# MoE start-up rework: the first two token tiles turned on TensorE, the expert bias rows loaded during attention, and tile-table register loads regrouped

A Trainium2 kernel in raw Bass, reviewed for correctness before it was run.

## The reference

~~~python
import numpy as np
import jax
import jax.numpy as jnp
def _softmax(x, axis=-1):
    return jax.nn.softmax(x, axis=axis)
def _gelu(x):
    return jax.nn.gelu(x, approximate=True)
def _silu(x):
    return jax.nn.silu(x)
def _sigmoid(x):
    return jax.nn.sigmoid(x)
def _layernorm(x, axis=-1, eps=1e-05):
    m = jnp.mean(x, axis=axis, keepdims=True)
    v = jnp.var(x, axis=axis, keepdims=True)
    return (x - m) / jnp.sqrt(v + eps)
def _scatter_add(tgt, idx, src, axis=0):
    return tgt.at[idx].add(src)
def _segment_sum(src, seg, n):
    return jax.ops.segment_sum(src, seg, n)
kernel_name = 'mk_flamingo_gated_d1_seqx_r4_b667d5'
def setup_inputs(seed: int=0):
    np.random.seed(seed)
    _w = jnp.asarray
    def _rec_inputs():
        import jax
        import jax.numpy as jnp
        _rk = jax.random.key(seed)
        x = -0.0003929 + 0.9999 * jax.random.normal(jax.random.fold_in(_rk, 1), (4, 512, 256), jnp.float32)
        _lenS = 512 - jax.random.randint(jax.random.fold_in(_rk, 7), (4,), 0, max(1, 512 // 4) + 1, jnp.int32)
        _lenS2 = 1601 - jax.random.randint(jax.random.fold_in(_rk, 8), (4,), 0, max(1, 1601 // 4) + 1, jnp.int32)
        _ctx_1024P = jax.random.normal(jax.random.fold_in(_rk, 11), (4, 16, 256), jnp.float32)
        _ctx_1024c = jax.random.dirichlet(jax.random.fold_in(_rk, 511), 0.3 * jnp.ones((16,), jnp.float32), (4, 1601))
        _ctx_1024t = jnp.einsum('bsk,bkd->bsd', _ctx_1024c, _ctx_1024P)
        _ctx_1024t = _ctx_1024t * jax.lax.rsqrt(jnp.mean(jnp.square(_ctx_1024t)) + 1e-12) * 0.953939
        ctx_1024 = -0.000514642 + 1.00011 * (_ctx_1024t + 0.3 * jax.random.normal(jax.random.fold_in(_rk, 611), (4, 1601, 256), jnp.float32))
        itok_BxS_0_511 = jax.random.randint(jax.random.fold_in(_rk, 12), (4, 512), 0, 128, jnp.int32)
        _g = jax.random.normal(jax.random.fold_in(_rk, 9001), (2, 1), jnp.float32)
        _g = jnp.sign(_g) * jnp.maximum(jnp.abs(_g), 1.0) + (_g == 0) * 1.0
        g_xattn = _g[0]
        g_ffn = _g[1]
        return (x, ctx_1024, itok_BxS_0_511, g_xattn, g_ffn)
    x, ctx_1024, itok_BxS_0_511, g_xattn, g_ffn = _rec_inputs()
    def _L0_xattn_setup():
        import jax, jax.numpy as jnp
        import numpy as np
        Q_DIM = 256
        KV_DIM = 256
        D_ATTN = 256
        N_HEADS = 16
        HDIM = D_ATTN // N_HEADS
        LOOKBACK = 3
        KW = LOOKBACK + 1
        SCALE = HDIM ** (-0.5)
        B, LQ, LKV = (4, 1024, 128)
        def _split_heads(x):
            b, l, _ = x.shape
            return x.reshape(b, l, N_HEADS, HDIM).transpose(0, 2, 1, 3)
        key = jax.random.key(seed)
        ks = jax.random.split(key, 6)
        q = jax.random.normal(ks[0], (B, LQ, Q_DIM), dtype=jnp.float32)
        kv_src = jax.random.normal(ks[1], (B, LKV, KV_DIM), dtype=jnp.float32)
        seg_id = jnp.sort(jax.random.randint(ks[2], (B, LQ), 0, LKV), axis=-1)
        Wq = jax.random.normal(ks[3], (D_ATTN, Q_DIM), dtype=jnp.float32) * Q_DIM ** (-0.5)
        Wkv = jax.random.normal(ks[4], (2 * D_ATTN, KV_DIM), dtype=jnp.float32) * KV_DIM ** (-0.5)
        Wo = jax.random.normal(ks[5], (Q_DIM, D_ATTN), dtype=jnp.float32) * D_ATTN ** (-0.5)
        return {'q': q, 'kv_src': kv_src, 'seg_id': seg_id, 'Wq': Wq, 'Wkv': Wkv, 'Wo': Wo}
    _L0_xattn_all = _L0_xattn_setup()
    _L0_xattn_in = {k: v for k, v in _L0_xattn_all.items() if k in ('Wq', 'Wkv', 'Wo')}
    del _L0_xattn_all
    def _L0_ffn_setup():
        import jax, jax.numpy as jnp
        import numpy as np
        TOP_K = 2
        key = jax.random.key(seed)
        ks = jax.random.split(key, 6)
        B, S, H, F, E = (4, 512, 256, 1024, 8)
        scale = 0.02
        x = jax.random.normal(ks[0], (B, S, H), dtype=jnp.float32)
        gate_w = jax.random.normal(ks[1], (E, H), dtype=jnp.float32) * scale
        w1 = jax.random.normal(ks[2], (E, H, F), dtype=jnp.float32) * scale
        b1 = jnp.zeros((E, F), dtype=jnp.float32)
        w2 = jax.random.normal(ks[3], (E, F, H), dtype=jnp.float32) * scale
        b2 = jnp.zeros((E, H), dtype=jnp.float32)
        return {'x': x, 'gate_w': gate_w, 'w1': w1, 'b1': b1, 'w2': w2, 'b2': b2}
    _L0_ffn_all = _L0_ffn_setup()
    _L0_ffn_in = {k: v for k, v in _L0_ffn_all.items() if k in ('gate_w', 'w1', 'b1', 'w2', 'b2')}
    del _L0_ffn_all
    return {'x': x, 'ctx_1024': ctx_1024, 'itok_BxS_0_511': itok_BxS_0_511, 'g_xattn': g_xattn, 'g_ffn': g_ffn, 'L0_xattn_Wq': _L0_xattn_in['Wq'], 'L0_xattn_Wkv': _L0_xattn_in['Wkv'], 'L0_xattn_Wo': _L0_xattn_in['Wo'], 'L0_ffn_gate_w': _L0_ffn_in['gate_w'], 'L0_ffn_w1': _L0_ffn_in['w1'], 'L0_ffn_b1': _L0_ffn_in['b1'], 'L0_ffn_w2': _L0_ffn_in['w2'], 'L0_ffn_b2': _L0_ffn_in['b2']}
def reference(x, ctx_1024, itok_BxS_0_511, g_xattn, g_ffn, L0_xattn_Wq, L0_xattn_Wkv, L0_xattn_Wo, L0_ffn_gate_w, L0_ffn_w1, L0_ffn_b1, L0_ffn_w2, L0_ffn_b2):
    import jax
    import jax.numpy as jnp
    def _L0_xattn_ref(q, kv_src, seg_id, Wq, Wkv, Wo):
        import jax, jax.numpy as jnp
        import numpy as np
        Q_DIM = 256
        KV_DIM = 256
        D_ATTN = 256
        N_HEADS = 16
        HDIM = D_ATTN // N_HEADS
        LOOKBACK = 3
        KW = LOOKBACK + 1
        SCALE = HDIM ** (-0.5)
        B, LQ, LKV = (4, 1024, 128)
        def _split_heads(x):
            b, l, _ = x.shape
            return x.reshape(b, l, N_HEADS, HDIM).transpose(0, 2, 1, 3)
        b, lq, _ = q.shape
        lkv = kv_src.shape[1]
        qh = _split_heads(q @ Wq.T)
        kv = kv_src @ Wkv.T
        k, v = jnp.split(kv, 2, axis=-1)
        kh = _split_heads(k)
        vh = _split_heads(v)
        offsets = jnp.arange(KW)
        gather = seg_id[:, :, None] - offsets
        neg_mask = gather < 0
        gc = jnp.clip(gather, 0, lkv - 1)
        b_idx = jnp.arange(b)[:, None, None]
        k_sel = kh[b_idx, :, gc].transpose(0, 3, 1, 2, 4)
        v_sel = vh[b_idx, :, gc].transpose(0, 3, 1, 2, 4)
        scores = jnp.einsum('bhqd,bhqkd->bhqk', qh, k_sel) * SCALE
        neg_inf = jnp.finfo(scores.dtype).min
        scores = jnp.where(neg_mask[:, None, :, :], neg_inf, scores)
        probs = jax.nn.softmax(scores, axis=-1)
        out = jnp.einsum('bhqk,bhqkd->bhqd', probs, v_sel)
        out = out.transpose(0, 2, 1, 3).reshape(b, lq, D_ATTN)
        return out @ Wo.T
    def _L0_ffn_ref(x, gate_w, w1, b1, w2, b2):
        import jax, jax.numpy as jnp
        import numpy as np
        TOP_K = 2
        E = gate_w.shape[0]
        gate_logits = jnp.einsum('bsh,eh->bse', x, gate_w)
        gate_probs = jax.nn.softmax(gate_logits, axis=-1)
        top_v, top_i = jax.lax.top_k(gate_probs, TOP_K)
        onehot = jax.nn.one_hot(top_i, E, dtype=x.dtype)
        comb_w = jnp.einsum('bsk,bske->bse', top_v, onehot)
        out = jnp.zeros_like(x)
        for e in range(E):
            h = jax.nn.silu(jnp.einsum('bsh,hf->bsf', x, w1[e]) + b1[e])
            y = jnp.einsum('bsf,fh->bsh', h, w2[e]) + b2[e]
            out = out + y * comb_w[..., e:e + 1]
        return out
    x = x + jnp.tanh(g_xattn[0]) * _L0_xattn_ref(_layernorm(x, axis=-1), ctx_1024, itok_BxS_0_511, L0_xattn_Wq, L0_xattn_Wkv, L0_xattn_Wo)
    x = x + jnp.tanh(g_ffn[0]) * _L0_ffn_ref(_layernorm(x, axis=-1), L0_ffn_gate_w, L0_ffn_w1, L0_ffn_b1, L0_ffn_w2, L0_ffn_b2)
    return x
_drawn_inputs = setup_inputs
def setup_inputs(seed=0):
    import zlib
    import numpy as np
    out = dict(_drawn_inputs(seed))
    spreads = {'L0_ffn_b1': (0.0, 0.8), 'L0_ffn_b2': (0.0, 0.381)}
    factors = {}
    for name, (base, spread) in spreads.items():
        noise = np.random.default_rng([zlib.crc32(name.encode()), seed]).standard_normal(out[name].shape)
        drawn = base * np.exp(spread * noise) if base else spread * noise
        out[name] = jnp.asarray(drawn.astype(out[name].dtype))
    for name, factor in factors.items():
        out[name] = (out[name] * factor).astype(out[name].dtype)
    return out
~~~

## The kernel before

This version passed the check below.

Parts that the change does not touch are left out, as marked.

~~~python
from contextlib import ExitStack, nullcontext
import concourse.bass as bass
from concourse import mybir
P = 128
F32 = mybir.dt.float32
F16 = mybir.dt.float16
BF16 = mybir.dt.bfloat16
I32 = mybir.dt.int32
U8 = mybir.dt.uint8
U32 = mybir.dt.uint32
ALU = mybir.AluOpType
ACT = mybir.ActivationFunctionType
AX_X = mybir.AxisListType.X
HEADS, WIN, TOP_K = 16, 4, 2
EPS = 1e-5
MASKED = -3.0e38
X_SCALE, W_SCALE, H_SCALE = 64.0, 64.0, 4.0
W_UNSCALE = 1.0 / (H_SCALE * W_SCALE) / W_SCALE
def flamingo_layer(nc, x, ctx_in, seg, g_xattn, g_ffn, Wq, Wkv, Wo, gate_w, w1, b1, w2, b2, out):
    B, S, D = x.shape
    CTX = ctx_in.shape[1]
    E, _, F = w1.shape
    T = B * S // P
    TPB = S // P
    HD = D // HEADS
    KC = D // P
    FC = F // P
    NT = T * TOP_K + E - 1
    FULL = T * TOP_K
    N_TOK = B * S
    CHUNKS = CTX // P
    CTX_ROWS = CTX + WIN - 1
    SLOTS, HOME = 8, 4
    LATE = T - 4
    SEEN = T - 5
    UNITS = 4 * E
    UC = KC * F // 2
    assert TPB == 4 and KC == 2 and FC == 8 and T == 16 and UNITS == 2 * T and D == 256
    XD = D + E
    xd = nc.dram_tensor("tokens_split", (N_TOK, XD), F32).ap()
    kv_near = [nc.dram_tensor(f"near_rows_{b}", (P, 2 * D), F32).ap() for b in range(B)]
    kv_all = nc.dram_tensor("all_rows", (B * CTX_ROWS, 2 * D), F32).ap()
# ... lines 43 to 52 left out
    with ExitStack() as ctx:
        def sb(name, shape, dt):
            return ctx.enter_context(nc.sbuf_tensor(name, shape, dt))
        def sem(name):
            return ctx.enter_context(nc.semaphore(name))
# ... lines 58 to 60 left out
        WT = sb("WT", [P, 2, KC, D], F32)
# ... lines 62 to 199 left out
        ps = ctx.enter_context(nc.psum_tensor("ps", [P, 8, 512], F32))
# ... lines 201 to 233 left out
        block = ctx.enter_context(nc.Block())
        def wait(eng, name, value):
            if not isinstance(value, int) or value > 0:
                eng.wait_ge(s[name], value)
        def slot(u):
            c = u % SLOTS
            if c < HOME:
                return sel[:, c, :, :]
            spot = 16 + 2 * (c - HOME)
            return w_parts[:, spot:spot + 2, :, :].rearrange("p u a c -> p (u a c)").bitcast(F32)\
                .rearrange("p (j c) -> p j c", j=WIN)
        def tiles_in(t, *lags):
            return [0 <= t + lag < T for lag in lags]
        def expert_steps(step, lead, lag):
            for q in range(-lead, NT + lag):
                step(q, q % 4, lambda d: 0 <= q + d < NT)
        def turned_at(u):
            return ps_x2T[:, 0:256] if u < LATE else ps[:, 2 * (u % 2), 0:256]
        def logits_at(u):
            return ps_logit[:, 0:E] if u < LATE or u % 2 else ps[:, 1, 0:E]
        def x2T_at(u):
            return x2T[:, :, :] if u < LATE else late_x2T[:, u % 2, :, :]
        def split_at(u):
            return xsplit[:, u % 3, :] if u < T - 3 else late_split[:, u - T + 3, :]
        def norm_call(u):
            return u // 2 if u < LATE else u - LATE // 2
        def inverse(some):
            return r_rs[:, some].rearrange("p (t o) -> p t o", o=1).to_broadcast([P, some.stop - some.start, E])
        def tile_count(eng):
            return eng.value_load(tiles_i[0:1, 0:1], min_val=FULL, max_val=NT)
        def filled(eng, tiles, q):
            return eng.If(tiles > q) if q >= FULL else nullcontext()
        def turned(eng, q):
            if q == 0:
                eng.wait_ge(s["xT_ok"], 1)
            else:
                eng.wait_ge(s[f"xT_in{q % 2}"], (q + 1) // 2 * 16)
        def at(v):
            return slice(v, v + 1) if isinstance(v, int) else bass.ds(v, 1)
        def spread_mid(ap, n):
            return ap.rearrange("p (o c) -> p o c", o=1).to_broadcast([P, n, ap.shape[1]])
        def place(v):
            return w_parts[:, at(v), :, :].rearrange("p u a c -> p (u a c)").bitcast(F32)
        def part(v, a):
            return w_parts[:, at(v), a, :].rearrange("p u c -> p (u c)")
        def unit_places(eng, places, u):
            rank, j = u // 4, u % 4
            if j == 0:
                places[:] = [eng.value_load(order_i[0:1, r:r + 1], min_val=1, max_val=E) if r else 0
                             for r in (rank, rank + 1)]
            before_, own = places
            return own * 4 + (j - 2), before_ * 4 + j if j < 2 else own * 4 + (j - 4)
        def flag(eng):
            eng.wait_ge(s["seg_flag"], 1)
            return eng.value_load(general_i[0:1, 0:1], min_val=0, max_val=1)
        def weights_in(eng, t):
            e, k = t // 2, t % 2
            rows = (w1_rows, w2_rows)[k]
            n = (D, F)[k]
            dst = w_parts[:, 2 * t + 2:2 * t + 4, :, :].rearrange("p u a c -> p (u a c)").bitcast(F32)\
                .rearrange("p (k n) -> p k n", k=n // P)
            eng.dma_start(dst, rows[e * n:e * n + n, :].rearrange("(k p) n -> p k n", p=P)).then_inc(s[f"w_in{k}"], 16)
        @block.sync
        def _(sp):
# ... lines 298 to 325 left out
                sp.wait_ge(s["kv_ok"], b + 1)
                sp.dma_start(kv_near[b], kv_sb[:, b, :]).then_inc(s[f"kv_out{b}"], 16)
                if b == 0:
                    tokens_in(3)
            def step(t):
                now, added = tiles_in(t, 0, -2)
                if now and t % 2 == 0 and t < 14:
                    sp.wait_ge(s["kprod"], t + 1)
                    weights_in(sp, t // 2)
                if t == T + 1:
                    sp.wait_ge(s["aT_ps"], T)
                    weights_in(sp, 10)
                if added:
                    sp.wait_ge(s["x1_ok"], t - 1)
                    sp.dma_start(out_v[t - 2], xs[:, t - 2, :]).then_inc(s["out_in"], 16)
                if t == 13:
                    for b in range(B):
                        sp.wait_ge(s[f"kv_out{b}"], 16)
                    sp.wait_ge(s["wT_ok"], 2)
                    sp.wait_ge(s["sel_in7"], 32)
                    for u in range(11, T):
                        weights_in(sp, u)
                if 14 <= t <= T:
                    sp.wait_ge(s["aT_ps"], t - 1)
                    weights_in(sp, t - 7)
            for t in range(T + 2):
                step(t)
            sp.wait_ge(s["comb_ok"], 3)
            sp.dma_start(xd_comb[:, SEEN:T, :], r_comb[:, SEEN:T, :]).then_inc(s["comb_in"], 16)
            sp.wait_ge(s["rt"], RT_LIST)
            tiles = tile_count(sp)
            def tokens_turned(q):
                with filled(sp, tiles, q):
                    sp.wait_ge(s[f"gathered{q % 4}"], 16 * (q // 4 + 1))
                    wait(sp, "h_ps", q * 2 - 2)
                    sp.dma_start(xT[q % 2], xg16[q % 4], transpose=True).then_inc(s[f"xT_in{q % 2}"], 16)
            tokens_turned(1)
            sp.wait_ge(s["out_in"], 16 * T)
            sp.wait_ge(s["x2_ok"], T - 1)
            sp.wait_ge(s["x2_last"], 1)
            sp.dma_start(b2_rows, b2.rearrange("(o e) n -> o (e n)", o=1).to_broadcast([P, E * D])).then_inc(s["b2_in"], 16)
            for q in range(2, NT):
                tokens_turned(q)
            for n in range(3):
                sp.wait_ge(s[f"xd_out{n}"], 16 * ((T - n + 2) // 3))
            sp.wait_ge(s["comb_in"], 32)
            sp.wait_ge(s["out_in"], 16 * T)
            wait(sp, "scattered", tiles * 16)
            sp.sem_inc(s["unused"], 1)
        @block.gpsimd
        def _(pool):
            pool.memset(ident[:, :], 0.0).then_inc(s["consts"], 1)
            pool.memset(not_ahead[:, :], 0.0).then_inc(s["consts"], 1)
            pool.memset(ones16[:, :], 1.0).then_inc(s["consts"], 1)
            pool.memset(half[:, :], -0.5).then_inc(s["consts"], 1)
            pool.memset(r_go[:, :, :], 1.0).then_inc(s["consts"], 1)
            pool.memset(far_ahead[:, :], -1.0).then_inc(s["consts"], 1)
# ... lines 383 to 414 left out
            def norms(u, n):
                some, i = slice(u % 4, u % 4 + n), norm_call(u)
                wait(pool, "x2_ok", u + n - 4)
                if u < LATE:
                    pool.wait_ge(s["squared"], u + n)
# ... lines 420 to 453 left out
            def shifts(some, found):
                pool.wait_ge(s["rt"], found)
                first = r_m8[:, some, 0:1].to_broadcast([P, some.stop - some.start, E])
                pool.tensor_tensor(r_tmp[:, some, :], logit[:, some, :], first, ALU.subtract).then_inc(s["shifts_ok"], 1)
# ... lines 458 to 485 left out
            pool.wait_ge(s["rt_exp"], 2)
            pool.wait_ge(s["rt"], RT_CUM)
            late = slice(SEEN, T)
            pool.tensor_scalar(r_p[:, late, :], r_ex[:, late, :], gate2[:, 0:1], None, ALU.mult).then_inc(s["comb_ok"], 1)
            pool.wait_ge(s["comb_ok"], 1)
            pool.tensor_tensor(r_p[:, late, :], r_p[:, late, :], r_m16[:, late, :], ALU.mult).then_inc(s["comb_ok"], 1)
            pool.wait_ge(s["rt"], RT_INVERSE)
            pool.wait_ge(s["comb_ok"], 2)
            pool.tensor_tensor(r_comb[:, late, :], r_p[:, late, :], inverse(late), ALU.mult).then_inc(s["comb_ok"], 1)
            for n in range(3):
                pool.wait_ge(s[f"xd_out{n}"], 16 * ((T - n + 2) // 3))
            pool.wait_ge(s["comb_in"], 32)
            pool.wait_ge(s["rt"], RT_SLOT)
            tiles = []
            def moe(q, k, live):
                if live(1):
                    if q == -1:
                        pool.wait_ge(s["rt"], RT_LIST)
                        tiles.append(tile_count(pool))
                    with filled(pool, tiles[0] if tiles else None, q + 1):
# ... lines 506 to 509 left out
                if live(4):
                    with filled(pool, tiles[0] if tiles else None, q + 4):
                        wait(pool, "slot_w_ok", q + 1)
                        pool.indirect_dma_start(xg[k], None, xd, bass.IndirectOffsetOnAxis(slot_row[:, at(q + 4)], 0))\
                            .then_inc(s[f"gathered{k}"], 16)
                if live(-1):
                    if q == 1:
                        pool.wait_ge(s["out_in"], 16 * T)
                    with filled(pool, tiles[0] if tiles else None, q - 1):
                        wait(pool, "scattered", q * 16 - 16)
# ... lines 520 to 526 left out
        def _(act):
# ... lines 528 to 539 left out
            act.wait_ge(s["wkvT_ps"], 1)
            act.activation(WkvT[:, 0, :], ps[:, 2, :], ACT.Copy).then_inc(s["wkvT_ok0"], 1)
            general = flag(act)
            def chunk(n):
                act.wait_ge(s["g_ctxT_ps"], n + 1)
                act.activation(ctxT_g.rearrange("p k c -> p (k c)"), ps[:, 6, 0:256], ACT.Copy).then_inc(s["g_ctxT"], 1)
                act.wait_ge(s["g_kv_ps"], n + 1)
                act.activation(kv_g, ps[:, 5, :], ACT.Copy).then_inc(s["g_kv"], 1)
            with act.If(general > 0):
                with act.Fori(0, B * (CHUNKS + 1)) as n:
                    chunk(n)
            def keys_values(b):
                act.wait_ge(s["kv_ps"], b + 1)
                act.activation(kv_sb[:, b, :], kv_bank[b], ACT.Copy).then_inc(s["kv_ok"], 1)
            keys_values(0)
            def first_x(u):
                act.wait_ge(s["shift1_ok"], 1 if u < TPB else 2)
                wait(act, "xnT_ps", u - 1)
                wait(act, "squared", u - 5)
# ... lines 559 to 575 left out
            def squares(u):
                n = u % 2
                act.wait_ge(s["x1_ok"], u + 1)
                act.wait_ge(s["xnT_ps"], min(u + 5, T))
                act.activation(xn[:, n, :], xs[:, u, :], ACT.Square, scale=-float(D), bias=mv2[:, u % 4, 0:1],
                               accum_out=mv2[:, u % 4, 1:2]).then_inc(s["squared"], 1)
            def second_x(u):
# ... lines 583 to 586 left out
                act.activation(x2[:, n, :], xs[:, u, :], ACT.Identity, scale=rstd2[:, c:c + 1],
                               bias=shift2[:, c:c + 1]).then_inc(s["x2_ok"], 1)
            def first_half(u):
                if u < T - 1:
                    act.wait_ge(s["x2_ok"], u + 1)
                else:
                    act.wait_ge(s["x2_last"], 1)
                if u < T - 3:
                    wait(act, f"xd_out{u % 3}", 16 * (u // 3))
                act.activation(split_at(u)[:, 0:D], x2[:, u % 2, :], ACT.Copy).then_inc(s["x2hi_ok"], 1)
            def token_out(u):
                act.wait_ge(s["xsplit_ok"], u + 1)
                act.dma_start(xd_v[u][:, 0:D], split_at(u).bitcast(F32)).then_inc(s[f"xd_out{u % 3}"], 16)
            def second_turned(u):
                act.wait_ge(s["x2T_ps"], u + 1)
                wait(act, "logit_ps", u if u < LATE else u - 1)
                act.activation(x2T_at(u).rearrange("p k c -> p (k c)"), turned_at(u), ACT.Copy).then_inc(s["x2T_ok"], 1)
            def logits_kept(u):
                act.wait_ge(s["logit_ps"], u + 1)
                act.activation(logit[:, u, :], logits_at(u), ACT.Copy, scale=1.0 / X_SCALE).then_inc(s["logit_ok"], 1)
            def exponentials_of(some, n):
                act.wait_ge(s["shifts_ok"], n)
                act.activation(r_ex[:, some, :], r_tmp[:, some, :], ACT.Exp).then_inc(s["rt_exp"], 1)
            first_x(0)
            act.wait_ge(s["wT_ps"], 1)
            act.activation(WqT.rearrange("p k c -> p (k c)"), ps[:, 6, :], ACT.Copy).then_inc(s["wT_ok"], 1)
            act.wait_ge(s["segt_ps"], 1)
            first_turned(0)
            first_x(1)
            act.activation(WoT.rearrange("p k c -> p (k c)"), ps[:, 7, :], ACT.Copy).then_inc(s["wT_ok"], 1)
            act.wait_ge(s["ctxT_ps"], 2)
            act.activation(ctxT[:, 1:3, :, :].rearrange("p b k c -> p (b k c)"), ps[:, 3, :], ACT.Copy)\
# ... lines 619 to 628 left out
            act.activation(gateT[:, :, :].rearrange("p k c -> p (k c)"), ps[:, 3, 0:KC * E], ACT.Copy)\
                .then_inc(s["small_T"], 1)
            act.activation(b1T[:, :], ps[:, 3, 64:64 + E * FC], ACT.Copy).then_inc(s["small_T"], 1)
            act.wait_ge(s["small_in"], 64)
            act.activation(tanh_g[:, :], gates[:, :], ACT.Tanh).then_inc(s["gates_t"], 1)
# ... lines 634 to 681 left out
            token_out(T - 1)
            act.wait_ge(s["rt"], RT_COMB)
            act.dma_start(xd_comb[:, 0:SEEN, :], r_comb[:, 0:SEEN, :]).then_inc(s["comb_in"], 16)
            exponentials_of(slice(SEEN, T), 2)
            act.activation(var2[:, 0:1], half[:, 0:1], ACT.Silu).then_inc(s["unused"], 1)
            act.wait_ge(s["row_ps"], 1)
            act.activation(pad_row[:, :], ps_row, ACT.Copy).then_inc(s["row_ok"], 1)
            act.wait_ge(s["row_ok"], 1)
            for e in range(E):
                act.activation(pad_hot[:, e, :], iota[:, :], ACT.Abs, bias=pad_row[:, e:e + 1], scale=-1.0)\
                    .then_inc(s["pad_hot_ok"], 1)
            act.wait_ge(s["span_ps"], 1)
            act.activation(e_col[:, :], ps_span[0:E, 0:2], ACT.Copy).then_inc(s["span_ok"], 1)
            act.wait_ge(s["pad_hot_ok"], E)
            act.activation(pad_hot[:, :, :], pad_hot[:, :, :], ACT.Relu, bias=r_go[:, 0, 1:2], scale=-1.0)\
                .then_inc(s["pad_hot_ok"], 1)
            act.wait_ge(s["pad_ps"], 1)
            act.activation(e_pad[:, :], ps_pad[0:E, 0:P], ACT.Copy).then_inc(s["pad_ok"], 1)
            act.wait_ge(s["tile_ps"], 1)
            act.activation(l_tile[:, :], ps_tile[:, 0:3 * NT], ACT.Copy).then_inc(s["tile_ok"], 1)
            places = []
            def split_weights(u):
                raw, to = unit_places(act, places, u)
                wait(act, "w_lo_ok", u - 1)
                act.activation(part(to, 0), place(raw), ACT.Copy, scale=W_SCALE).then_inc(s["w_hi_ok"], 1)
            act.wait_ge(s["rt"], RT_ORDER)
            for k in range(2):
                act.wait_ge(s[f"w_in{k}"], 16 * E)
            for u in range(2):
                split_weights(u)
            act.wait_ge(s["xT_ps"], 1)
            act.activation(xT[0].rearrange("p a c -> p (a c)"), ps_x16[:, 0:512], ACT.Copy).then_inc(s["xT_ok"], 1)
            def rows_scaled(t):
                with filled(act, tiles, t):
                    act.wait_ge(s["y_sum_ok"], t + 1)
                    act.wait_ge(s["slot_w_ok"], t + 1)
                    wait(act, "scattered", t * 16 - 48)
                    act.activation(y_sb[t % 4], y_low[t % 2], ACT.Copy, scale=slot_w[:, at(t)]).then_inc(s["y_ok"], 1)
            def moe(q, k, live):
                if live(-2) and q >= FULL:
                    rows_scaled(q - 2)
                if live(0):
                    n = k % 2
                    with filled(act, tiles, q):
                        e = act.value_load(tile_e[0:1, at(q)], min_val=0, max_val=E - 1)
                        biases = b1T[:, bass.ds(e * FC, FC)]
                        for c in range(FC):
                            if c % 4 == 0:
                                act.wait_ge(s["h_ps"], q * 2 + (c // 4 + 1))
                                wait(act, "hlo_ok", q * 2 - 4 + (c // 4 + 1))
                            act.activation(h32[n][:, c * P:c * P + P], ps_h[n][:, c * P:c * P + P], ACT.Silu,
                                           bias=biases[:, c:c + 1], scale=1.0 / (X_SCALE * W_SCALE))\
                                .then_inc(s["silu_ok"], 1)
                if live(-2) and q < FULL:
                    rows_scaled(q - 2)
                if q < UNITS - 4:
                    split_weights(q + 4)
                if q == 0:
                    act.wait_ge(s["from_ps"], 1)
                    act.activation(e_from[:, :], ps_from[0:E, 0:1], ACT.Copy).then_inc(s["from_ok"], 1)
                    act.wait_ge(s["from_ok"], 1)
                    act.activation(e_prev[:, :], ones16[0:E, :], ACT.Copy, scale=e_from[:, 0:1]).then_inc(s["prev_ok"], 1)
            act.wait_ge(s["rt"], RT_LIST)
            tiles = tile_count(act)
            expert_steps(moe, 2, 2)
        @block.tensor
        def _(pe):
            def spin(n, bank=5):
                for _ in range(n):
                    pe.matmul(ps[:, bank, 0:P], ones16[:, :], ones16[:, :], start=True, stop=True)
            pe.wait_ge(s["consts"], 3)
            spin(28)
            pe.wait_ge(s["consts"], 7)
# ... lines 755 to 758 left out
            def context_turn(b, bank, first):
                for c in range(KC):
                    mm = pe.transpose(ps[:, bank, first + c * P:first + c * P + P], ctx0[:, b, c * P:c * P + P], ident[:, :])
                return mm
            pe.wait_ge(s["ctx_in0"], 16)
            context_turn(0, 0, 0).then_inc(s["ctxT_ps"], 1)
# ... lines 765 to 831 left out
            def second_turn(u):
                if u < T - 1:
                    pe.wait_ge(s["x2_ok"], u + 1)
                else:
                    pe.wait_ge(s["x2_last"], 1)
                if u < LATE:
                    wait(pe, "logit_ok", u)
# ... lines 839 to 908 left out
            spin(36)
            pe.wait_ge(s["rt"], RT_CUM)
            last = r_cum[:, :, T - 1:T].rearrange("p e o -> p (e o)")
            pe.matmul(ps_members, ones16[:, :], last, start=True, stop=True).then_inc(s["rt_ps"], 1)
            pe.matmul(ps_row, ones16[:, :], last, start=True, stop=False)
            pe.matmul(ps_row, far_ahead[:, :], r_m16[:, 0, :], start=False, stop=False)
            pe.matmul(ps_row, ident16[:, :], row16[:, :], start=False, stop=True).then_inc(s["row_ps"], 1)
            pe.matmul(ps_base, not_ahead[:, :], r_m16[:, :, :], start=True, stop=False)
            pe.matmul(ps_base, ones16[:, :], r_cum[:, :, :].rearrange("p e t -> p t e"), start=False, stop=True)\
                .then_inc(s["rt_ps"], 1)
            spin(48)
            pe.wait_ge(s["rt"], RT_FIRST)
            pe.matmul(ps_span[0:E, 0:1], r_first[0:1, :], ident[0:1, 0:1], start=True, stop=True)
            pe.matmul(ps_span[0:E, 1:2], r_first[0:1, :], ident[0:1, 0:1], start=True, stop=False)
            pe.matmul(ps_span[0:E, 1:2], r_tf[0:1, :], ident[0:1, 0:1], start=False, stop=True).then_inc(s["span_ps"], 1)
            def rows_into_list(first, last):
                for n in range(first, last):
                    mm = pe.matmul(ps_list[:, 1:NT + 1], row_hot[:, n // 2, :, n % 2], col_tok[:, n // 2, :, n % 2],
                                   start=(n == 0), stop=(n == 2 * T - 1))
                return mm
            spin(8)
            pe.wait_ge(s["pad_hot_ok"], E + 1)
# ... lines 931 to 933 left out
            spin(8)
            pe.wait_ge(s["rt"], RT_ROWS)
            rows_into_list(0, 8)
            spin(4)
            pe.wait_ge(s["rt"], RT_ROWS + 1)
            rows_into_list(8, 16)
            pe.wait_ge(s["tables"], TABLES)
            pe.matmul(ps_tile[:, NT:2 * NT], e_row[:, :], e_own[:, :], start=True, stop=True)
            pe.matmul(ps_tile[:, 2 * NT:3 * NT], ones16[0:E, :], e_new[:, :], start=True, stop=True)
            pe.wait_ge(s["pad_ok"], 1)
            pe.matmul(ps_tile[:, 0:NT], e_pad[:, :], e_new[:, :], start=True, stop=True).then_inc(s["tile_ps"], 1)
            pe.wait_ge(s["rt"], RT_ROWS + 2)
            rows_into_list(16, 24)
            spin(2)
            pe.wait_ge(s["rt"], RT_ROWS + 3)
            rows_into_list(24, 2 * T).then_inc(s["list_ps"], 1)
            spin(72)
            pe.wait_ge(s["rt"], RT_LIST)
            tiles = tile_count(pe)
            before_of = [pe.alloc_register(f"before_{n}") for n in range(8 + NT - FULL - 4)]
            expert_of = [pe.alloc_register(f"expert_{n}") for n in range(8 + NT - FULL - 4)]
            w_bytes = w_parts[:, :, :, :].rearrange("p u a c -> p (u a c)").bitcast(U8)
            def block_byte(register, top):
                return pe.snap(pe.snap(register, min_val=0, max_val=top) * (4 * 2 * UC * 2))
            def weights_at(first, unit, part, column, n):
                return w_bytes[:, bass.ds(first + (((unit * 2 + part) * UC + column) * 2), n * 2)].bitcast(F16)
            def up_chunk(q, n, c, first):
                products = []
                for kc in range(KC):
                    hi = weights_at(first, kc, 0, c * P, P)
                    lo = weights_at(first, kc, 1, c * P, P)
                    products += [(hi, xT[n][:, kc, :]), (hi, xT[n][:, KC + kc, :]), (lo, xT[n][:, kc, :])]
                for i, (w, xx) in enumerate(products):
                    mm = pe.matmul(ps_h[n][:, c * P:c * P + P], w, xx, start=(i == 0), stop=(i == len(products) - 1))
                if c % 4 == 3:
                    mm.then_inc(s["h_ps"], 1)
            def down_chunk(q, n, c, first):
                both = weights_at(first, KC + c // 4, 0, c % 4 * D, 2 * UC).rearrange("p (a c) -> p a c", a=2)[:, :, 0:D]
                rhi = weights_at(first, KC + c // 4, 0, c % 4 * D, D)
                hi, lo = h_hi[n][:, c * P:c * P + P], h_lo[n][:, c * P:c * P + P]
                sides = ps_y[n].rearrange("p (a c) -> p a c", a=2)
                if c < FC - 1:
                    pe.matmul(sides, hi, both, start=(c == 0), stop=False)
                    mm = pe.matmul(ps_y[n][:, 0:D], lo, rhi, start=False, stop=False)
                    if c == FC // 2 - 1:
                        mm.then_inc(s["y_half"], 1)
                else:
                    pe.matmul(ps_y[n][:, 0:D], lo, rhi, start=False, stop=False)
                    pe.matmul(sides, hi, both, start=False, stop=True).then_inc(s["y_ps"], 1)
            def first_tokens():
                pe.wait_ge(s["gathered0"], 16)
                for h in range(4):
                    mm = pe.transpose(ps_x16[:, h * P:h * P + P], xg16[0][:, h * P:h * P + P], ident16[:, :])
                mm.then_inc(s["xT_ps"], 1)
            first_place = []
            def register(t):
                return t % 8 if t < FULL + 4 else 8 + t - FULL - 4
            def registers_for(t):
                n, some = register(t), slice(t, min(t + 4, NT))
                count = some.stop - some.start
                pe.reg_load(before_of[n:n + count], tile_p[0:1, some])
                pe.reg_load(expert_of[n:n + count], tile_e[0:1, some])
            def moe(q, k, live):
                n = (k + 1) % 2
                if q == -2:
                    registers_for(0)
                    first_place.append(block_byte(before_of[0], E))
                    first_tokens()
                if q == 0:
                    pe.wait_ge(s["rt"], RT_PREV)
                    pe.matmul(ps_from[0:E, 0:1], r_prev[0:1, :], ident[0:1, 0:1], start=True, stop=True)\
                        .then_inc(s["from_ps"], 1)
                if q == 2:
                    pe.wait_ge(s["prev_ok"], 1)
                    pe.matmul(ps_prev[:, 0:NT], e_prev[:, :], e_own[:, :], start=True, stop=True)\
                        .then_inc(s["prev_ps"], 1)
                if k == 3 and q < FULL - 4:
                    pe.wait_ge(s["w_lo_ok"], q + 3)
                if k == 1 and 0 < q < FULL:
                    pe.wait_ge(s["w_lo_ok"], q + 3)
                up, down = before_of[register(min(q + 1, NT - 1))], expert_of[register(max(q - 1, 0))]
                if q + 1 >= FULL:
                    with filled(pe, tiles, q - 1):
                        first = block_byte(down, E - 1)
# ... lines 1018 to 1021 left out
                    if live(1):
                        with filled(pe, tiles, q + 1):
                            first = block_byte(up, E)
                            turned(pe, q + 1)
                            for c in range(FC):
                                up_chunk(q + 1, n, c, first)
                else:
                    if q == -1:
                        spin(6)
                    if live(1):
                        up_first = first_place[0] if q == -1 else block_byte(up, E)
                        turned(pe, q + 1)
                    if live(-1):
                        down_first = block_byte(down, E - 1)
                        wait(pe, "y_sum_ok", q - 2)
                    for c in range(FC):
                        if c % 4 == 0:
                            wait(pe, "hlo_ok", q * 2 - 1 + c // 4)
                        if live(1):
                            up_chunk(q + 1, n, c, up_first)
                        if live(-1):
                            down_chunk(q - 1, n, c, down_first)
                if k == 2 and q + 2 < FULL + 4:
                    if q == 2:
                        pe.wait_ge(s["rt"], RT_PLACES)
                    registers_for(q + 2)
                if q == FULL - 4:
                    registers_for(FULL + 4)
            expert_steps(moe, 2, 1)
        @block.vector
        def _(dve):
            v = nc.vector
            dve.wait_ge(s["consts"], 10)
            v.tensor_copy(ident16[:, :], ident[:, :]).then_inc(s["cast_consts"], 1)
            v.tensor_copy(iota[:, :], iota_i[:, :]).then_inc(s["cast_consts"], 1)
            v.tensor_copy(tok_f[:, :], tok_i[:, :]).then_inc(s["cast_consts"], 1)
            v.tensor_copy(twice[:, :, :], iota_i[:, :].rearrange("p (r o) -> p r o", o=1).to_broadcast([P, P, 2]))\
                .then_inc(s["cast_consts"], 1)
            v.tensor_copy(tok16[:, :], tok_i[:, :])
            dve.wait_ge(s["cast_consts"], 4)
            v.tensor_scalar(steps[:, :], iota[:, 0:T], float(P), None, ALU.mult).then_inc(s["cast_consts"], 1)
            v.tensor_tensor(eye[:, :, :], spread_mid(iota[:, 0:E], E),
                            iota[:, 0:E].rearrange("p (e o) -> p e o", o=1).to_broadcast([P, E, E]), ALU.is_equal)\
                .then_inc(s["cast_consts"], 1)
            dve.wait_ge(s["cast_consts"], 6)
# ... lines 1067 to 1140 left out
            def residual(u):
# ... lines 1142 to 1145 left out
                if u < LATE:
                    wait(dve, "shift2_ok", norm_call(u - 4) + 1 if u >= 4 else 0)
                    v.scalar_tensor_tensor(out=row, in0=ps_o[:, 0:D], scalar=tanh_g[:, 0:1], in1=row, op0=ALU.mult,
                                           op1=ALU.add, accum_out=mv2[:, u % 4, 0:1]).then_inc(s["x1_ok"], 1)
# ... lines 1150 to 1170 left out
            def link(ins):
                done[0] += 1
                ins.then_inc(s["rt"], 1)
                dve.wait_ge(s["rt"], done[0])
            def by_expert(ap):
                return ap.rearrange("p (t o) -> p t o", o=1).to_broadcast([P, ap.shape[1], E])
# ... lines 1177 to 1191 left out
            def last_x():
# ... lines 1193 to 1197 left out
                v.tensor_scalar(x2[:, 1, :], xs[:, T - 1, :], mv2[:, c:c + 1, 0], rstd2[:, c:c + 1], ALU.subtract, ALU.mult)\
                    .then_inc(s["x2_last"], 1)
            early, late = slice(0, SEEN), slice(SEEN, T)
            top_two(early)
# ... lines 1202 to 1252 left out
            v.memset(tile_p[:, 0:4], 0)
            def count(ins):
                done[0] += 1
                ins.then_inc(s["rt"], 1)
            def spread_pairs(ap, n):
                return ap.rearrange("p (n o i) -> p n o i", o=1, i=2).to_broadcast([P, ap.shape[1] // 2, n, 2])
# ... lines 1259 to 1264 left out
            for h in range(2):
                dve.wait_ge(s["rt"], RT_HOT + 1 + h)
                count(v.tensor_tensor(col_tok[:, halves_of[h], :, :], col_tok[:, halves_of[h], :, :],
                                      spread_pairs(tok16[:, :], NT), ALU.mult))
# ... lines 1269 to 1319 left out
            def halves(q, n, h):
                cols = slice(512 * h, 512 * h + 512)
                dve.wait_ge(s["silu_ok"], q * FC + 4 * (h + 1))
                wait(dve, "y_ps" if h else "y_half", q - 1)
                v.tensor_scalar(h_hi[n][:, cols], h32[n][:, cols], H_SCALE, None, ALU.mult).then_inc(s["hhi_ok"], 1)
                dve.wait_ge(s["hhi_ok"], q * 2 + (h + 1))
                v.scalar_tensor_tensor(out=h_lo[n][:, cols], in0=h32[n][:, cols], scalar=H_SCALE,
                                       in1=h_hi[n][:, cols], op0=ALU.mult, op1=ALU.subtract).then_inc(s["hlo_ok"], 1)
            def moe(q, k, live):
# ... lines 1329 to 1343 left out
                if live(1):
                    with filled(dve, tiles, q + 1):
                        halves(q + 1, m, 0)
                if q + 1 < FULL and live(-1):
                    rows_out(q, k, m)
            def rows_out(q, k, m):
                with filled(dve, tiles, q - 1):
                    t = q - 1
                    if t % 4 == 0:
                        some = slice(t, min(t + 4, NT))
                        dve.reg_load(expert_of[0:some.stop - t], tile_e[0:1, some])
                    own = b2_rows[:, bass.ds(dve.snap(expert_of[t % 4], min_val=0, max_val=E - 1) * D, D)]
                    dve.wait_ge(s["y_ps"], q)
                    wait(dve, "y_ok", q - 2)
                    if t == 0:
                        dve.wait_ge(s["b2_in"], 16)
                    v.scalar_tensor_tensor(out=y_low[m], in0=own, scalar=H_SCALE * W_SCALE, in1=ps_y[m][:, D:2 * D],
                                           op0=ALU.mult, op1=ALU.add).then_inc(s["y_low_ok"], 1)
                    wait(dve, "y_low_ok", q)
                    v.tensor_tensor(y_low[m], ps_y[m][:, 0:D], y_low[m], ALU.add).then_inc(s["y_sum_ok"], 1)
            expert_steps(moe, 2, 1)
RT_SEEN, RT_COMB = 2, 8
RT_TOP, RT_CUM, RT_INVERSE, RT_FIRST, RT_HOT, RT_ROWS, RT_ORDER = 10, 13, 15, 22, 27, 32, 38
RT_SLOT, RT_LIST, RT_PREV, RT_PLACES = 42, 45, 49, 50
TABLES = 3
_INS = ["x", "ctx_1024", "itok_BxS_0_511", "g_xattn", "g_ffn", "L0_xattn_Wq", "L0_xattn_Wkv", "L0_xattn_Wo",
        "L0_ffn_gate_w", "L0_ffn_w1", "L0_ffn_b1", "L0_ffn_w2", "L0_ffn_b2"]
def kernel(**inputs):
    import numpy as _np
    import concourse.bacc as _bacc
    from concourse import mybir as _mybir
    from concourse.bass_utils import run_bass_kernel_spmd as _run
    nc = _bacc.Bacc("TRN2", target_bir_lowering=False, num_devices=1)
    arrays, args = {}, []
    for name in _INS:
        a = _np.ascontiguousarray(inputs[name])
        arrays[f"in_{name}"] = a
        args.append(nc.dram_tensor(f"in_{name}", a.shape, _mybir.dt.from_np(a.dtype), kind="ExternalInput").ap())
    shape = inputs["x"].shape
    args.append(nc.dram_tensor("out_0", shape, _mybir.dt.float32, kind="ExternalOutput").ap())
    flamingo_layer(nc, *args)
    r = _run(nc, [arrays], core_ids=[0])
    return r.results[0]["out_0"]
~~~

## The change

The change shortens the start of the expert phase. The second token tile is now transposed on TensorE through `ps_x16` and copied out by ScalarE, as the first already was, so the SP transposes begin at tile 2. The broadcast load of `b2` moves from behind the last token tile into the attention loop at trip 14, once the rows it overwrites have been used. The PE register loads are split per table, with a separate group of four for the last tiles issued earlier.

~~~diff
--- before.py
+++ after.py
@@ -263,12 +263,12 @@
             return eng.value_load(tiles_i[0:1, 0:1], min_val=FULL, max_val=NT)
         def filled(eng, tiles, q):
             return eng.If(tiles > q) if q >= FULL else nullcontext()
         def turned(eng, q):
-            if q == 0:
-                eng.wait_ge(s["xT_ok"], 1)
+            if q < TURNED:
+                eng.wait_ge(s["xT_ok"], q + 1)
             else:
-                eng.wait_ge(s[f"xT_in{q % 2}"], (q + 1) // 2 * 16)
+                eng.wait_ge(s[f"xT_in{q % 2}"], (q - TURNED) // 2 * 16 + 16)
         def at(v):
             return slice(v, v + 1) if isinstance(v, int) else bass.ds(v, 1)
         def spread_mid(ap, n):
             return ap.rearrange("p (o c) -> p o c", o=1).to_broadcast([P, n, ap.shape[1]])
@@ -337,8 +337,13 @@
                     weights_in(sp, 10)
                 if added:
                     sp.wait_ge(s["x1_ok"], t - 1)
                     sp.dma_start(out_v[t - 2], xs[:, t - 2, :]).then_inc(s["out_in"], 16)
+                if t == 14:
+                    sp.wait_ge(s["out_in"], 16 * 12)
+                    sp.wait_ge(s["x2_ok"], E)
+                    sp.dma_start(b2_rows, b2.rearrange("(o e) n -> o (e n)", o=1).to_broadcast([P, E * D]))\
+                        .then_inc(s["b2_in"], 16)
                 if t == 13:
                     for b in range(B):
                         sp.wait_ge(s[f"kv_out{b}"], 16)
                     sp.wait_ge(s["wT_ok"], 2)
@@ -358,14 +363,9 @@
                 with filled(sp, tiles, q):
                     sp.wait_ge(s[f"gathered{q % 4}"], 16 * (q // 4 + 1))
                     wait(sp, "h_ps", q * 2 - 2)
                     sp.dma_start(xT[q % 2], xg16[q % 4], transpose=True).then_inc(s[f"xT_in{q % 2}"], 16)
-            tokens_turned(1)
-            sp.wait_ge(s["out_in"], 16 * T)
-            sp.wait_ge(s["x2_ok"], T - 1)
-            sp.wait_ge(s["x2_last"], 1)
-            sp.dma_start(b2_rows, b2.rearrange("(o e) n -> o (e n)", o=1).to_broadcast([P, E * D])).then_inc(s["b2_in"], 16)
-            for q in range(2, NT):
+            for q in range(TURNED, NT):
                 tokens_turned(q)
             for n in range(3):
                 sp.wait_ge(s[f"xd_out{n}"], 16 * ((T - n + 2) // 3))
             sp.wait_ge(s["comb_in"], 32)
@@ -708,10 +708,12 @@
             for k in range(2):
                 act.wait_ge(s[f"w_in{k}"], 16 * E)
             for u in range(2):
                 split_weights(u)
-            act.wait_ge(s["xT_ps"], 1)
-            act.activation(xT[0].rearrange("p a c -> p (a c)"), ps_x16[:, 0:512], ACT.Copy).then_inc(s["xT_ok"], 1)
+            def first_tokens(q):
+                act.wait_ge(s["xT_ps"], q + 1)
+                act.activation(xT[q].rearrange("p a c -> p (a c)"), ps_x16[:, 0:512], ACT.Copy).then_inc(s["xT_ok"], 1)
+            first_tokens(0)
             def rows_scaled(t):
                 with filled(act, tiles, t):
                     act.wait_ge(s["y_sum_ok"], t + 1)
                     act.wait_ge(s["slot_w_ok"], t + 1)
@@ -735,8 +737,10 @@
                 if live(-2) and q < FULL:
                     rows_scaled(q - 2)
                 if q < UNITS - 4:
                     split_weights(q + 4)
+                if q == -1:
+                    first_tokens(1)
                 if q == 0:
                     act.wait_ge(s["from_ps"], 1)
                     act.activation(e_from[:, :], ps_from[0:E, 0:1], ACT.Copy).then_inc(s["from_ok"], 1)
                     act.wait_ge(s["from_ok"], 1)
@@ -949,10 +953,10 @@
             rows_into_list(24, 2 * T).then_inc(s["list_ps"], 1)
             spin(72)
             pe.wait_ge(s["rt"], RT_LIST)
             tiles = tile_count(pe)
-            before_of = [pe.alloc_register(f"before_{n}") for n in range(8 + NT - FULL - 4)]
-            expert_of = [pe.alloc_register(f"expert_{n}") for n in range(8 + NT - FULL - 4)]
+            before_of = [pe.alloc_register(f"before_{n}") for n in range(12)]
+            expert_of = [pe.alloc_register(f"expert_{n}") for n in range(12)]
             w_bytes = w_parts[:, :, :, :].rearrange("p u a c -> p (u a c)").bitcast(U8)
             def block_byte(register, top):
                 return pe.snap(pe.snap(register, min_val=0, max_val=top) * (4 * 2 * UC * 2))
             def weights_at(first, unit, part, column, n):
@@ -979,27 +983,27 @@
                         mm.then_inc(s["y_half"], 1)
                 else:
                     pe.matmul(ps_y[n][:, 0:D], lo, rhi, start=False, stop=False)
                     pe.matmul(sides, hi, both, start=False, stop=True).then_inc(s["y_ps"], 1)
-            def first_tokens():
-                pe.wait_ge(s["gathered0"], 16)
+            def first_tokens(q):
+                pe.wait_ge(s[f"gathered{q}"], 16)
+                wait(pe, "xT_ok", q)
                 for h in range(4):
-                    mm = pe.transpose(ps_x16[:, h * P:h * P + P], xg16[0][:, h * P:h * P + P], ident16[:, :])
+                    mm = pe.transpose(ps_x16[:, h * P:h * P + P], xg16[q][:, h * P:h * P + P], ident16[:, :])
                 mm.then_inc(s["xT_ps"], 1)
             first_place = []
             def register(t):
-                return t % 8 if t < FULL + 4 else 8 + t - FULL - 4
-            def registers_for(t):
-                n, some = register(t), slice(t, min(t + 4, NT))
-                count = some.stop - some.start
-                pe.reg_load(before_of[n:n + count], tile_p[0:1, some])
-                pe.reg_load(expert_of[n:n + count], tile_e[0:1, some])
+                return t % 8 if t < NT - 4 else 8 + t - (NT - 4)
+            def registers_for(t, registers, table):
+                n = register(t)
+                pe.reg_load(registers[n:n + 4], table[0:1, t:t + 4])
             def moe(q, k, live):
                 n = (k + 1) % 2
                 if q == -2:
-                    registers_for(0)
+                    registers_for(0, before_of, tile_p)
+                    registers_for(0, expert_of, tile_e)
                     first_place.append(block_byte(before_of[0], E))
-                    first_tokens()
+                    first_tokens(0)
                 if q == 0:
                     pe.wait_ge(s["rt"], RT_PREV)
                     pe.matmul(ps_from[0:E, 0:1], r_prev[0:1, :], ident[0:1, 0:1], start=True, stop=True)\
                         .then_inc(s["from_ps"], 1)
@@ -1040,14 +1044,19 @@
                         if live(1):
                             up_chunk(q + 1, n, c, up_first)
                         if live(-1):
                             down_chunk(q - 1, n, c, down_first)
-                if k == 2 and q + 2 < FULL + 4:
-                    if q == 2:
-                        pe.wait_ge(s["rt"], RT_PLACES)
-                    registers_for(q + 2)
-                if q == FULL - 4:
-                    registers_for(FULL + 4)
+                if q == -1:
+                    first_tokens(1)
+                if q == 2:
+                    pe.wait_ge(s["rt"], RT_PLACES)
+                if k == 2 and 0 < q < FULL:
+                    registers_for(q + 2, before_of, tile_p)
+                    registers_for(q + 2, expert_of, tile_e)
+                if q == 8:
+                    registers_for(NT - 4, before_of, tile_p)
+                if q == 12:
+                    registers_for(NT - 4, expert_of, tile_e)
             expert_steps(moe, 2, 1)
         @block.vector
         def _(dve):
             v = nc.vector
@@ -1364,8 +1373,9 @@
             expert_steps(moe, 2, 1)
 RT_SEEN, RT_COMB = 2, 8
 RT_TOP, RT_CUM, RT_INVERSE, RT_FIRST, RT_HOT, RT_ROWS, RT_ORDER = 10, 13, 15, 22, 27, 32, 38
 RT_SLOT, RT_LIST, RT_PREV, RT_PLACES = 42, 45, 49, 50
+TURNED = 2
 TABLES = 3
 _INS = ["x", "ctx_1024", "itok_BxS_0_511", "g_xattn", "g_ffn", "L0_xattn_Wq", "L0_xattn_Wkv", "L0_xattn_Wo",
         "L0_ffn_gate_w", "L0_ffn_w1", "L0_ffn_b1", "L0_ffn_w2", "L0_ffn_b2"]
 def kernel(**inputs):
~~~

## The check

The check is the build for the chip, then a run in the instruction-level simulator with its race detector on. The run must end, and the outputs must be finite and agree with the reference within bounds. The ways it can end:

A. it passes
B. a data race: two accesses to the same memory (SBUF, PSUM or DRAM) that nothing orders, a PSUM bank conflict among them
C. a semaphore race: a wait that different increments can meet, or an increment or clear that is not ordered with a wait and can change what the wait sees
D. deadlock or hang: instructions wait on each other for ever, whether the build finds the cycle, the simulator stops, or the run times out
E. NaN or inf turns up in an output or on the way
F. wrong values: finite, but they differ from the reference by more than the check allows
G. a read of memory that was never written or still holds another tile's data, or an access out of bounds
H. the build refuses the kernel: no space, an operand or instruction that the hardware rules do not allow, or a check of the builder such as low-precision accumulation
I. the chip stops the program with an error

## The review, before the run

Constants: T = 16, E = 8, FULL = 32, NT = 39, TURNED = 2.

**b2_rows and `out_in` (least trusted).** The old waits (`out_in` at 16*T, `x2_ok` at T-1, `x2_last`) imply that `b2_rows` lies over `xs`. 8*256 floats is eight token rows, and the new `x2_ok >= E` fits rows 0 to 7. Those rows are still read by the output DMAs `sp.dma_start(out_v[t - 2], xs[:, t - 2, :])`, and `out_in` is there to prove those reads finished.

The new block stands after `if added:` in the same trip. Trips 2 to 14 have then issued rows 0 to 12: thirteen DMAs, 208 increments when all land. The wait is `sp.wait_ge(s["out_in"], 16 * 12)`, or 192. SP has not waited on `out_in` before, so nothing orders one output DMA's completion against another's.

Twelve whole completions out of thirteen meet the wait whichever one is missing, and row 0 could be the missing one. The Trainium skill, "DMA: Bandwidth & Descriptors", says completion is not FIFO per issuing engine and asks for one semaphore per in-flight slot.

The other visible DMA waits avoid this. They ask for the full issued count (`16 * T`, `16 * E`, `comb_in` 32), rotate semaphores (`xd_out{u % 3}`, `xT_in{q % 2}`, `gathered{k}`), or allow one transfer in flight (`scattered`). Twelve would be the full count just before this trip's output DMA; after it the full count is 13. A checker that models each queue as FIFO would accept the wait; one that does not would see an ambiguous wait, and behind it a write over rows still being read.

**Progress at trip 14.** SP has already passed `x1_ok >= 13`. `x2_ok >= 8` comes from ScalarE's `second_x(7)`, which needs nothing SP issues later. No cycle found.

**xT and its counts.** Tiles 0 and 1 wait for `xT_ok` 1 and 2. Tiles 2 and 3 wait for 16 on `xT_in0` and `xT_in1`, and tile 4 for 32 on `xT_in0`. These match SP issuing from tile 2. SP overwrites `xT[0]` after `h_ps >= 2` and `xT[1]` after `h_ps >= 4`; each follows PE's reads of the ScalarE copy. Safe.

**ps_x16.** The second transpose waits with `wait(pe, "xT_ok", q)`, so tile 0's copy has finished. `up_chunk(1)` follows `turned(pe, 1)`, so sharing a bank with `ps_h[1]` would be harmless. `spin(6)` comes earlier and uses bank 5.

The bank itself is not shown. PE now reaches the `ps_from` matmul of trip 0 while ScalarE may still be copying tile 1. A shared bank would collide, and sharing with `ps_h[0]` would destroy tile 0's products. This is a second, smaller doubt.

**first_tokens order.** PE runs it at the end of trip -1 and ScalarE after `split_weights(3)`. `gathered1` does not depend on either. The two meet without a cycle. Gather 5 reuses `xg[1]`; its ordering is in hidden lines, which probably call `turned` or follow `h_ps`.

**Registers.** `register(t)` gives t % 8 below 35, and 8 to 11 for 35 to 38. Trip 30 loads tiles 32 to 35 into 0 to 3, whose last earlier use is tile 27 at trip 28. The loads at trips 8 and 12 read columns 35:39, inside NT. `RT_PLACES` is waited at trip 2 before later `tile_p` entries are read. Twelve registers per table against eleven is two more in total; small build risk.

**Shapes and numerics.** Tile 1 uses the same four F16 transposes and copy as tile 0. `b2_in` is still waited before its first use. No new arithmetic.

Chances: A 31%, B 13%, C 46%, D 3%, E 0.5%, F 2%, G 1.5%, H 2.5%, I 0.5%.

Forecast: C

## The result

The version failed with a semaphore race.

~~~text
SemaphoreRace: SP (I-245) waits for semaphore $197 out_in >= 192, which can be met by SP (I-198) (incremented it to 16), SP (I-200) (incremented it to 32), SP (I-204) (incremented it to 48), SP (I-206) (incremented it to 64), SP (I-210) (incremented it to 80), SP (I-212) (incremented it to 96), SP (I-216) (incremented it to 112), SP (I-218) (incremented it to 128), SP (I-222) (incremented it to 144), SP (I-224) (incremented it to 160), SP (I-228) (incremented it to 176), SP (I-230) (incremented it to 192) and also by SP (I-200) (incremented it to 32), SP (I-204) (incremented it to 48), SP (I-206) (incremented it to 64), SP (I-210) (incremented it to 80), SP (I-212) (incremented it to 96), SP (I-216) (incremented it to 112), SP (I-218) (incremented it to 128), SP (I-222) (incremented it to 144), SP (I-224) (incremented it to 160), SP (I-228) (incremented it to 176), SP (I-230) (incremented it to 192), SP (I-243) (incremented it to 208): on hardware the wait may pass after either.
~~~

## The repair

A later version passed the same check. Against the failing version:

~~~diff
--- before.py
+++ after.py
@@ -333,19 +333,19 @@
                     sp.wait_ge(s["kprod"], t + 1)
                     weights_in(sp, t // 2)
                 if t == T + 1:
                     sp.wait_ge(s["aT_ps"], T)
                     weights_in(sp, 10)
                 if added:
                     sp.wait_ge(s["x1_ok"], t - 1)
                     sp.dma_start(out_v[t - 2], xs[:, t - 2, :]).then_inc(s["out_in"], 16)
                 if t == 14:
-                    sp.wait_ge(s["out_in"], 16 * 12)
+                    sp.wait_ge(s["out_in"], 16 * 13)
                     sp.wait_ge(s["x2_ok"], E)
                     sp.dma_start(b2_rows, b2.rearrange("(o e) n -> o (e n)", o=1).to_broadcast([P, E * D]))\
                         .then_inc(s["b2_in"], 16)
                 if t == 13:
                     for b in range(B):
                         sp.wait_ge(s[f"kv_out{b}"], 16)
                     sp.wait_ge(s["wT_ok"], 2)
                     sp.wait_ge(s["sel_in7"], 32)
                     for u in range(11, T):
~~~

## Why

The fault is the pair of lines placed in trip 14 of SP's attention loop. The trip first runs `sp.dma_start(out_v[t - 2], xs[:, t - 2, :]).then_inc(s["out_in"], 16)` and then `sp.wait_ge(s["out_in"], 16 * 12)`.

An output DMA is issued in every trip where `added` holds, which is 0 <= t - 2 < 16. By the wait in trip 14, trips 2 to 14 have issued rows 0 to 12. That is thirteen DMAs, worth 13 * 16 = 208 increments. The wait asks for 12 * 16 = 192, one whole DMA short of what has been issued.

In the lines shown, SP never waits on `out_in` before this point, so no earlier wait fixes which DMAs have landed. The message shows this with two sets. The first is the twelve increments from I-198 to I-230. The second leaves out I-198 and adds I-243, which the tool counts to 208. By the count above I-243 is row 12, issued in this same trip, and I-198 is row 0.

Both sets sum to 192, and the wait cannot tell them apart. In the second, row 0's output DMA is the one still open.

This matters because the wait guards a write: `sp.dma_start(b2_rows, ...)` follows it. `b2_rows` holds 8 * 256 floats per partition, the size of eight rows of `xs`. The old placement waited for `out_in` at `16 * T`, for `x2_ok` at `T - 1` and for `x2_last`. The new one also waits for `x2_ok` at `E`. Together these suggest that the buffer lies over `xs` rows 0 to 7. Its declaration is in a left-out part, so the overlap is an inference.

The old code was sound on this point. After the loop all sixteen output DMAs had been issued, and `16 * T` is the full count of sixteen. Moving the load earlier kept the idea of a count but chose one below the number issued.

The repair changes that number only: `sp.wait_ge(s["out_in"], 16 * 13)`. Now 208 is the full count issued before the wait. In the lines shown only these DMAs increment `out_in`, and the next one is issued by SP after the wait. The value can therefore be reached only when all thirteen have landed, rows 0 to 7 among them.

The wait now proves all thirteen, so the write follows every output read issued so far. The price is that SP also waits for row 12, just issued, which the write may not need. Its cost in time is not run. Putting the block before `if added:` would make 12 the full count; that is not run either.

Nothing else changed between the failing and the passing version. The `x2_ok` wait, the `xT_ok` and `xT_in` counts, the second use of `ps_x16`, the twelve registers and the new register loads all passed as they stood, so they have nothing to do with this failure.

The evidence does not settle whether any byte was overwritten too early in the failing version. The tool objected to the wait itself and reported no conflicting access.

## On a chip

The Trainium skill ("DMA: Bandwidth & Descriptors") says that completion is not FIFO per issuing engine and that a shared semaphore can fill from a later DMA's early engine completions: if each output DMA uses sixteen engines, fifteen finished ones give 15 * 13 = 195, so the wait for 192 can pass with one engine far behind. If `b2_rows` overlies `xs`, a row still being sent out could then take bias data. Whether it would is not settled, since the bias load runs on the same SP queue behind the output DMAs, and no run on a chip is shown.

## The review in hindsight

The review was right on both the place and the letter. The deciding step was counting what had been issued when the wait executes: "Trips 2 to 14 have then issued rows 0 to 12: thirteen DMAs, 208 increments when all land", against a wait for 192. It depended on noticing that the new block stands after `if added:` in the same trip.

One flaw is the weight given to a pass, 31%, on the ground that "A checker that models each queue as FIFO would accept the wait". The review had listed evidence against that itself: the visible DMA waits use full counts, rotated semaphores or one transfer in flight, a habit that suggests queue order is not trusted.

Its argument also spoke only of whole DMAs missing. Partial counts from several DMAs can meet 192 as well, which makes the wait weaker still.

The second doubt, the bank of `ps_x16`, is closed, as far as this check goes, by the repaired version, which passed with those lines unchanged.

## What to carry to other kernels

When a wait on a DMA semaphore is moved or its number changed, count every increment issued on that semaphore before the wait in program order, including the one issued in the same trip just above it. If the number is below that total, and no earlier wait fixes which of those DMAs have landed, the wait does not say which have, even when all come from one engine. Before the memory they read is reused, check that the wait asks for the full count issued and that no other increment can come before it, or that earlier waits allow only one transfer in flight, or that each transfer has its own semaphore and is waited for.
